# A change to a kernel

A Trainium2 kernel in raw Bass for eight cores. Each change is traced through the code before it is run; then its result is given, and at the end why.

## The inputs

From the reference program:

~~~python
kernel_name = 'mk_seq_postln_d1_jaxref_1024_7baab9'
~~~

The reference program's inputs, by name, type and shape, before any split over the cores:

~~~text
L0_attn_hidden_states: float32 [16, 2048, 1024]
L0_attn_Wq: float32 [1024, 1024]
L0_attn_Wk: float32 [1024, 1024]
L0_attn_Wv: float32 [1024, 2048]
L0_attn_Wg: float32 [1024, 2048]
L0_attn_Wgk1: float32 [1024, 16]
L0_attn_Wgk2: float32 [16, 1024]
L0_attn_bgk2: float32 [1024]
L0_attn_g_norm_w: float32 [512]
L0_attn_Wo: float32 [2048, 1024]
L0_ffn_W_fc: float32 [4096, 1024]
L0_ffn_b_fc: float32 [4096]
L0_ffn_A_fc: float32 [16, 1024]
L0_ffn_B_fc: float32 [4096, 16]
L0_ffn_W_proj: float32 [1024, 4096]
L0_ffn_b_proj: float32 [1024]
L0_ffn_A_proj: float32 [16, 4096]
L0_ffn_B_proj: float32 [1024, 16]
~~~

## The kernel

This version passes the check below. Parts that the changes do not touch are left out, as marked.

~~~python
import contextlib
import math
import numpy as np
import concourse.bass as bass
import concourse.mybir as mybir
from concourse.bass_utils import run_bass_kernel_spmd
F32 = mybir.dt.float32
BF16 = mybir.dt.bfloat16
AF = mybir.ActivationFunctionType
ALU = mybir.AluOpType
AX = mybir.AxisListType
D = 1024
FF = 4096
NT = 8
NTOK = NT * 512
NS = 16 * NT
EPS = 1e-5
MAGIC = 12582912.0
C_NLN16, C_MAGIC, C_NH, C_GNW = 0, 1, 2, 3
# ... lines 20 to 22 left out
C_EL = 28
C_AM = 92
# ... lines 25 to 32 stand in the diff
pe_t1 pe_gk pe_v pe_g pe_kt pe_o pe_kv pe_ot pe_qk pe_lo pe_wo pe_x1t pe_fc pe_pp pe_pj
ve_t1 ve_b ve_scm ve_kt ve_st ve_ogt ve_og ve_q ve_am ve_scl ve_mg ve_ms
ve_wo ve_bn ve_ag ve_xb ve_xt ve_pj ve_b2 ve_a2 ve_y
ac_v ac_g ac_e ac_l ac_eq ac_ss ac_pc ac_mg ac_h ac_xt
# ... lines 37 to 52 left out
T1_AT = {16 * t - 5: t for t in range(1, NT)}
GK_AT = {0: 2, 4: 3}
QK_AT = {2: 1, 6: 2, 10: 3}
for _t in range(1, NT):
    for _h in range(4):
        GK_AT[16 * _t - 4 + _h] = 4 * _t + _h
        QK_AT[16 * _t - 3 + _h] = 4 * _t + _h
P_AMP, P_WO, P_BF, P_BP, P_QF, P_QP, P_END = 32, 64, 80, 84, 85, 117, 149
# ... lines 61 to 73 stand in the diff
def quant_before(g):
    return sum(1 for p in range(P_QF, P_END) if STEP_OF[p] < g)
def qk_before(g):
    return 1 + sum(1 for a in QK_AT if a < g)
def used(p):
    if p < P_WO:
        return "ve_am", p + 1
    if p < P_QF:
        return "ac_pc", p - P_WO + 1
    return "ve_mg", 2 * (p - P_QF + 1)
def stores(p):
    return sum(1 for i in range(p % 2, p + 1, 2) if P_WO <= i < P_BF or i >= P_QF)
def build_program():
    nc = bass.Bass("TRN2", target_bir_lowering=False)
    w = {}
    for name, shape in [
        ("xT", [128, NT * 4096]), ("xin", [NTOK, D]),
        ("Wq", [128, 8192]), ("Wk", [128, 8192]), ("Wv", [128, 16384]), ("Wg", [128, 16384]),
        ("Wgk1", [128, 128]), ("Wgk2", [16, D]), ("bgk2", [1, D]), ("gnw", [128, 4]), ("Wo", [2 * D, D]),
        ("WfcT", [128, 32768]), ("bfc", [128, 32]), ("Afc", [16, D]), ("BfcT", [16, FF]),
        ("WpjT", [128, 32768]), ("bpj", [128, D]), ("Apj", [16, FF]), ("BpjT", [16, D]),
        ("kfc", [128, 3]),
    ]:
        w[name] = nc.dram_tensor(name, shape, F32, kind="ExternalInput").ap()
    kb = nc.dram_tensor("kb", [128, 768], BF16, kind="ExternalInput").ap()
    kone = nc.dram_tensor("kone", [1, 512], BF16, kind="ExternalInput").ap()
    yout = nc.dram_tensor("y", [NTOK, D], F32, kind="ExternalOutput").ap()
    def scratch(name, shape, dt=BF16):
        return nc.dram_tensor(name, shape, dt, kind="Internal").ap()
# ... lines 103 to 108 left out
    wov = w["Wo"].rearrange("(k p) c -> p k c", p=128)
    es = contextlib.ExitStack()
    with es:
        def S_(name, shape, dt=BF16):
            return es.enter_context(nc.sbuf_tensor(name, shape, dt))
# ... lines 114 to 116 left out
        mskT = S_("mskT", [128, 128])
# ... lines 118 to 121 left out
        def col(i, n=1):
            return cols[:, i:i + n]
        def f32(a, n):
            return mem[:, a:a + 2 * n].bitcast(F32)
# ... lines 126 to 132 left out
        xT = [mem[:, 16384 + i * 4096:16384 + (i + 1) * 4096] for i in range(2)]
# ... lines 134 to 137 left out
        gs = [mem[:, 31232 + i * 512:31232 + (i + 1) * 512] for i in range(4)]
        og = [mem[:, 33280 + i * 512:33280 + (i + 1) * 512] for i in range(3)]
# ... lines 140 to 146 stand in the diff
        wo, wfc = wts[:, 0:16384], wts[:, 16384:49152]
        og2 = mem[:, 0:8192]
# ... lines 149 to 152 left out
        bpj = f32(53248, 1024)
        R = [es.enter_context(nc.psum_tensor("r%d" % i, [128, 512], F32)) for i in range(4)]
        O = [es.enter_context(nc.psum_tensor("o%d" % i, [128, 512], F32)) for i in range(2)]
        psc = es.enter_context(nc.psum_tensor("psc", [128, 512], F32))
        pt = es.enter_context(nc.psum_tensor("pt", [128, 1024], BF16))
        PB = [R[2], R[3], O[0], O[1]]
# ... lines 159 to 163 left out
        def x1b(j):
            return og2[:, j * 2048:j * 2048 + 1024]
# ... lines 166 to 200 stand in the diff
                elif P_QF <= p < P_QP:
                    dst = wfc_s[:, (p - P_QF) * 1024:(p - P_QF + 1) * 1024]
                elif p >= P_QP:
                    dst = wpj_s[:, (p - P_QP) * 1024:(p - P_QP + 1) * 1024]
                else:
                    return
                sem, val = used(p)
                e.wait_ge(s[sem], val)
                e.dma_start(out=dst, in_=qb[p % 2]).then_inc(s["qs%d" % (p % 2)], 16)
# ... lines 210 to 216 left out
                            in_=xv[:, 4 * t + j, :]).then_inc(s["x2_%d%d" % (t % 2, j)], 16)
            def load_ring(m):
# ... lines 219 to 230 stand in the diff
                        e.dma_start(out=row[0:1, 0:128], in_=col(C_T1),
                                    allow_slow_non_contiguous=True).then_inc(s["sc_dma"], 16)
                    if g == STEP_OF[p0] + 2:
                        e.wait_ge(s["ve_scl"], 8 * key + 4)
                        e.dma_start(out=col(C_T2), in_=row[0:1, 0:128],
                                    allow_slow_non_contiguous=True).then_inc(s["sc_dma"], 16)
# ... lines 237 to 241 left out
                if g == 116:
                    e.wait_ge(s["pe_qk"], 128)
                    for i in range(2):
                        e.wait_ge(s["qs%d" % i], 16 * stores(P_BF - 2 + i))
                    e.dma_start(out=wo, in_=wo_s[:, :]).then_inc(s["wo_l"], 16)
                if g == 118:
                    e.wait_ge(s["ve_q"], 128)
                    for i in range(4):
                        e.wait_ge(s["so%d" % i], 16 * 4)
                    load_og(0)
            e.wait_ge(s["pe_o"], NS)
# ... lines 253 to 258 stand in the diff
            for i in range(8):
                e.dma_start(out=wfc[:, i * 4096:(i + 1) * 4096],
                            in_=wfc_s[:, i * 4096:(i + 1) * 4096]).then_inc(s["wf%d" % i], 16)
            e.wait_ge(s["pe_lo"], 128)
# ... lines 263 to 286 left out
                for j in range(4):
                    e.wait_ge(s["ys_%d%d" % (i, j)], 16 * (NT // 2))
# ... lines 289 to 295 stand in the diff
                e.dma_start(out=wq[:, h * 2048:(h + 1) * 2048],
                            in_=w["Wq"][:, h * 2048:(h + 1) * 2048]).then_inc(s["wqk%d" % h], 16)
# ... lines 298 to 303 left out
            e.dma_start(out=lor[0:16, 0:1024], in_=w["Afc"][:, :]).then_inc(s["lorl"], 16)
            e.dma_start(out=lor[32:48, 0:4096], in_=w["Apj"][:, :]).then_inc(s["lorl"], 16)
            def state_k(g):
                t, c, h = tch(g)
                e.wait_ge(s["ve_q"], 16 * t + 4 * h + 4)
                if g >= 2:
                    e.wait_ge(s["pe_kt"], g - 1)
                for oo in range(2):
                    o = 2 * h + oo
                    ce = C_EL + (t % 2) * 32 + o * 4 + c
                    kk = e.tensor_scalar(out=ks[g % 2][:, oo * 128:(oo + 1) * 128],
# ... lines 315 to 321 stand in the diff
                    state_k(g + 1)
                if g >= 1:
# ... lines 324 to 327 left out
                    e.tensor_scalar(out=col(C_SSQ + u % 4), in0=col(C_SSQ + u % 4), scalar1=EPS, op0=ALU.add,
                                    scalar2=None).then_inc(s["gp_ms"], 1)
                    e.wait_ge(s["gp_ms"], u + 1)
                    e.tensor_tensor(out=col(C_R + u % 4), in0=col(C_SSQ + u % 4), in1=col(C_NH),
                                    op=ALU.pow).then_inc(s["gp_r"], 1)
                if g % 16 == 1 and g // 16 + 1 < NT:
# ... lines 334 to 337 left out
                    e.dma_start(out=xT[t % 2], in_=w["xT"][:, t * 4096:(t + 1) * 4096]
                                ).then_inc(s["xt%d" % (t % 2)], 16)
            def rstd(n, c0, ag, tmp, done):
                e.wait_ge(s[ag], n)
                e.tensor_scalar(out=lnc[:, c0 + 13:c0 + 14], in0=lnc[:, c0 + 13:c0 + 14], scalar1=EPS, op0=ALU.add,
                                scalar2=None).then_inc(s[tmp], 1)
                e.wait_ge(s[tmp], n)
                e.tensor_tensor(out=lnc[:, c0 + 14:c0 + 15], in0=lnc[:, c0 + 13:c0 + 14], in1=col(C_NH),
                                op=ALU.pow).then_inc(s[done], 1)
            def ln1(t):
# ... lines 348 to 350 left out
                for j in range(4):
# ... lines 352 to 355 left out
                    e.tensor_scalar(out=xj, in0=xj, scalar1=lnc[:, 15 * j + 12:15 * j + 13], op0=ALU.subtract,
                                    scalar2=lnc[:, 15 * j + 14:15 * j + 15], op1=ALU.mult).then_inc(s["gp_xn"], 1)
                    if n == 0:
                        e.wait_ge(s["bpj_l"], 16)
                    e.wait_ge(s["gp_xn"], n + 1)
                    e.tensor_tensor(out=xj, in0=xj, in1=bpj, op=ALU.add).then_inc(s["gp_x1"], 1)
            ln1(0)
            for t in range(NT):
                if t + 1 < NT:
                    ln1(t + 1)
                for j in range(4):
# ... lines 367 to 394 stand in the diff
            gate(1, 0)
# ... lines 396 to 419 stand in the diff
                        e.wait_ge(s["wv%d" % h], 16)
                    for k in range(8):
                        mm = e.matmul(out=R[0][:], lhsT=x0[:, k * 512 + c * 128:k * 512 + (c + 1) * 128],
# ... lines 423 to 432 stand in the diff
                        e.wait_ge(s["wg_%d" % h], 16)
                    for k in range(8):
                        mm = e.matmul(out=R[1][:], lhsT=x0[:, k * 512 + c * 128:k * 512 + (c + 1) * 128],
# ... lines 436 to 456 stand in the diff
                    for d in range(2):
                        b = (2 * h + d) * 512 + c * 128
                        e.matmul(out=psc[:, 0:128], lhsT=ki[:, b:b + 128],
                                 rhs=qg[:, b:b + 128], start=(d == 0), stop=(d == 1))
                    e.wait_ge(s["gp_ks"], g + 1)
                    for d in range(2):
# ... lines 463 to 468 stand in the diff
                    if u >= 2:
                        e.wait_ge(s["ve_og"], u - 1)
                    if prev is not None:
                        e.wait_ge(s["ve_st"], 2 * prev + 2)
# ... lines 473 to 478 left out
                    e.wait_ge(s["ac_v"], u + 1)
                    e.matmul(out=O[u % 2][:], lhsT=scm[u % 4], rhs=vt[u % 3], start=(prev is None),
# ... lines 481 to 498 stand in the diff
                        e.wait_ge(s["ve_ogt"], z)
                    for b in range(4):
                        mm = e.transpose(out=pt[:, b * 128:(b + 1) * 128],
                                         in_=og[z % 3][:, b * 128:(b + 1) * 128], identity=ident[:])
                    mm.then_inc(s["pe_ot"], 1)
                if g in QK_AT:
# ... lines 505 to 546 stand in the diff
                    if i >= 2:
                        e.wait_ge(s["ve_wo"], 8 * t + i - 1)
                    elif t == 0:
                        e.wait_ge(s["ve_mg"], 127 + i)
                        e.wait_ge(s["ac_v" if i == 0 else "ac_g"], NS)
                    else:
                        e.wait_ge(s["ac_h"], 32 * (t - 1) + 31 + i)
                    if t == 0 and i == 0:
                        e.wait_ge(s["wo_l"], 16)
                    if dh == 0:
                        e.wait_ge(s["og2_%d" % j], 16 * (t + 1))
                    for k in range(16):
                        mm = e.matmul(out=R[i % 2][:], lhsT=og2[:, j * 2048 + k * 128:j * 2048 + (k + 1) * 128],
                                      rhs=wo[:, k * 1024 + dh * 512:k * 1024 + (dh + 1) * 512],
                                      start=(k == 0), stop=(k == 15))
                    mm.then_inc(s["pe_wo"], 1)
            def x1_t(t):
                e.wait_ge(s["ve_xb"], 4 * t + 4)
                if t == 0:
                    e.wait_ge(s["ve_ogt"], NS)
                    e.wait_ge(s["ve_kt"], NS)
                for k in range(8):
# ... lines 569 to 571 left out
                    for j in range(4):
                        mm = e.transpose(out=pxt[k % 2][:, j * 128:(j + 1) * 128],
                                         in_=x1b(j)[:, k * 128:(k + 1) * 128], identity=ident[:])
                    mm.then_inc(s["pe_x1t"], 1)
            def proj(t, dh):
                for k in range(32):
                    m = 16 * t + 8 * dh + k // 4
                    if k % 4 == 0:
                        e.wait_ge(s["pr%d" % (m % 4)], 16 * (m // 4 + 1))
                    for j in range(4):
                        if k == 0:
                            if t == 0 and dh == 0:
                                if j < 2:
                                    e.wait_ge(s["ve_st"], 2 * NS - 1 + j)
                                else:
                                    e.wait_ge(s["ve_og"], NS - 3 + j)
                            else:
                                e.wait_ge(s["ve_pj"], 8 * t + 4 * dh - 3 + j)
                        if dh == 0 and j == 0:
                            e.wait_ge(s["ac_h"], 32 * t + k + 1)
                        mm = e.matmul(out=PB[j][:], lhsT=h1[:, k * 512 + j * 128:k * 512 + (j + 1) * 128],
                                      rhs=ring[m % 4][:, (k % 4) * 512:(k % 4 + 1) * 512],
                                      start=(k == 0), stop=(k == 31))
                        if k == 31 and j < 3:
                            mm.then_inc(s["pe_pj"], 1)
                    if k % 4 == 3:
                        mm.then_inc(s["pe_pp"], 1)
            out_proj(0)
            x1_t(0)
            for t in range(NT):
                for o in range(32):
# ... lines 603 to 611 left out
                    for k in range(8):
                        mm = e.matmul(out=R[o % 2][:], lhsT=wfc[:, o * 1024 + k * 128:o * 1024 + (k + 1) * 128],
                                      rhs=x1T[:, k * 512:(k + 1) * 512], start=(k == 0), stop=(k == 7))
                    mm.then_inc(s["pe_fc"], 1)
# ... lines 616 to 618 left out
                if t + 1 < NT:
                    x1_t(t + 1)
# ... lines 621 to 627 stand in the diff
                    if q >= 1:
                        e.wait_ge(s["ve_b"], 2 * q - 1 + oo)
                    e.activation(out=sp[oo], in_=R[2 + oo][:], func=AF.Exp, scale=-1.0).then_inc(s["ac_e"], 1)
                for oo in range(2):
                    e.wait_ge(s["ac_e"], 2 * q + oo + 1)
                    e.activation(out=sp[oo], in_=sp[oo], func=AF.Ln, bias=1.0).then_inc(s["ac_l"], 1)
            def gate_out(q):
                for oo in range(2):
                    o = 2 * (q % 4) + oo
                    ce = C_EL + (q // 4 % 2) * 32 + o * 4
                    i = 2 * (q % 2) + oo
                    e.wait_ge(s["ve_b"], 2 * q + oo + 1)
                    if q >= 2:
                        e.wait_ge(s["ve_q"], 4 * q - 4)
                    if q >= 8:
                        e.wait_ge(s["ve_st"], 2 * (16 * (q // 4 - 1) - 4 + q % 4) + 2)
                    e.activation(out=eq[i], in_=bb[oo], func=AF.Exp, scale=-1.0 / 16.0, bias=col(C_NLN16)
                                 ).then_inc(s["ac_eq"], 1)
# ... lines 646 to 655 stand in the diff
                    e.wait_ge(s["pe_v"], g + 1)
# ... lines 657 to 668 stand in the diff
                        e.wait_ge(s["ac_ss"], u)
                    if u >= 4:
# ... lines 671 to 698 stand in the diff
                    e.wait_ge(s["ve_st"], 2 * NS)
                for k in range(1, 8, 2):
                    e.wait_ge(s["pe_x1t"], 8 * t + k + 1)
                    e.activation(out=x1T[:, k * 512:(k + 1) * 512], in_=pxt[1], func=AF.Copy,
                                 bias=0.0).then_inc(s["ac_xt"], 1)
# ... lines 704 to 706 left out
            for i in range(2):
                e.wait_ge(s["qs%d" % i], 16 * stores(P_END - 2 + i))
            for t in range(NT):
                for o in range(32):
                    e.wait_ge(s["pe_fc"], 32 * t + o + 1)
                    e.activation(out=h1[:, o * 512:(o + 1) * 512], in_=R[o % 2][:], func=AF.Gelu,
                                 scale=col(C_SF), bias=col(C_BFC + o)).then_inc(s["ac_h"], 1)
                if t + 1 < NT:
# ... lines 715 to 721 stand in the diff
                    e.wait_ge(s["pe_gk"], 8 * t)
                e.tensor_copy(out=t1a[0:16, :], in_=R[2][0:16, :]).then_inc(s["ve_t1"], 1)
            def scan(q):
                for oo in range(2):
                    e.wait_ge(s["ac_l"], 2 * q + oo + 1)
                    if q >= 1:
# ... lines 728 to 736 stand in the diff
                        last = 4 * (q % 4) + 3 if q < 8 else 16 * (q // 4) - 4 + q % 4
                        e.wait_ge(s["pe_o"], last + 1)
# ... lines 739 to 745 stand in the diff
                crcp, cs, cr2 = (C_RCPF, C_SF, C_R2F) if key == 0 else (C_RCPP, C_SP, C_R2P)
                if step == 0:
                    e.wait_ge(s["ve_am"], 32 * (key + 1))
                    e.tensor_reduce(out=col(C_T1), in_=col(C_AM + 32 * key, 32), op=ALU.max,
                                    axis=AX.X).then_inc(s["ve_scl"], 1)
                elif step == 2:
                    e.wait_ge(s["sc_dma"], 32 * key + 16)
                    e.tensor_reduce(out=cols[0:1, C_T0:C_T0 + 1], in_=row[0:1, 0:128], op=ALU.max,
                                    axis=AX.X).then_inc(s["ve_scl"], 1)
                    e.wait_ge(s["ve_scl"], v0 + 2)
                    e.memset(row[0:1, 0:128], 1.0).then_inc(s["ve_scl"], 1)
                    e.wait_ge(s["ve_scl"], v0 + 3)
                    e.tensor_scalar(out=row[0:1, 0:128], in0=row[0:1, 0:128], scalar1=cols[0:1, C_T0:C_T0 + 1],
                                    op0=ALU.mult, scalar2=None).then_inc(s["ve_scl"], 1)
                elif step == 4:
                    e.wait_ge(s["sc_dma"], 32 * key + 32)
                    e.tensor_scalar(out=col(cs), in0=col(C_T2), scalar1=1.0 / 127.0, op0=ALU.mult,
                                    scalar2=None).then_inc(s["ve_scl"], 1)
                    e.reciprocal(out=col(C_T0), in_=col(C_T2)).then_inc(s["ve_scl"], 1)
                    e.wait_ge(s["ve_scl"], v0 + 6)
                    e.tensor_scalar(out=col(crcp), in0=col(C_T0), scalar1=127.0, op0=ALU.mult,
                                    scalar2=None).then_inc(s["ve_scl"], 1)
# ... lines 768 to 777 stand in the diff
                    t1_out(T1_AT[g])
                if g < NS:
# ... lines 780 to 782 left out
                        e.wait_ge(s["pe_o"], g - 3)
                    e.tensor_mul(scm[g % 4], psc[:, 0:128], mskT[:]).then_inc(s["ve_scm"], 1)
# ... lines 785 to 791 stand in the diff
                    prev = before(u)
                    for d in range(2):
# ... lines 794 to 796 left out
                        if prev is None:
                            e.tensor_copy(out=sl, in_=R[2 + d][:]).then_inc(s["ve_st"], 1)
                        else:
# ... lines 800 to 805 stand in the diff
                        e.wait_ge(s["so%d" % (z % 4)], 16 * (z // 4))
                    e.tensor_copy(out=ogT[z % 4], in_=pt[:, 0:512]).then_inc(s["ve_ogt"], 1)
                if 0 <= u < NS:
                    e.wait_ge(s["gp_r"], u + 1)
                    if u >= 3:
                        e.wait_ge(s["pe_ot"], u - 2)
# ... lines 812 to 836 stand in the diff
            def norm(n, src, c0, bn, ag):
                for hf in range(2):
                    e.bn_stats(out=lnc[:, c0 + 6 * hf:c0 + 6 * hf + 6],
                               in_=src[:, hf * 512:(hf + 1) * 512]).then_inc(s[bn], 1)
                e.wait_ge(s[bn], 2 * n + 2)
                e.bn_aggr(out=lnc[:, c0 + 12:c0 + 14], in_=lnc[:, c0:c0 + 12]).then_inc(s[ag], 1)
            def ln1(t):
                def to_bf(j):
                    n = 4 * t + j
                    e.wait_ge(s["gp_rs"], n + 1)
                    e.tensor_scalar(out=x1b(j), in0=xr[t % 2][:, j * 1024:(j + 1) * 1024],
                                    scalar1=lnc[:, 15 * j + 12:15 * j + 13], op0=ALU.subtract,
                                    scalar2=lnc[:, 15 * j + 14:15 * j + 15], op1=ALU.mult).then_inc(s["ve_xb"], 1)
                for j in range(4):
                    n = 4 * t + j
                    xj = xr[t % 2][:, j * 1024:(j + 1) * 1024]
                    sem, val = xs(t, j)
                    e.wait_ge(s[sem], val)
                    for dh in range(2):
                        e.wait_ge(s["pe_wo"], 8 * t + 2 * j + dh + 1)
                        e.tensor_tensor(out=xj[:, dh * 512:(dh + 1) * 512], in0=R[dh][:],
                                        in1=xj[:, dh * 512:(dh + 1) * 512], op=ALU.add).then_inc(s["ve_wo"], 1)
# ... lines 859 to 869 left out
            def add_proj(t, dh):
                for j in range(4):
                    xj = xr[t % 2][:, j * 1024 + dh * 512:j * 1024 + (dh + 1) * 512]
                    if j < 3:
                        e.wait_ge(s["pe_pj"], 6 * t + 3 * dh + j + 1)
                    else:
                        e.wait_ge(s["pe_pp"], 16 * t + 8 * dh + 8)
                    e.wait_ge(s["gp_x1"], 4 * t + j + 1)
                    e.scalar_tensor_tensor(out=xj, in0=PB[j][:], scalar=col(C_SP), op0=ALU.mult, in1=xj,
                                           op1=ALU.add).then_inc(s["ve_pj"], 1)
            def ln2(t):
                def finish(j):
# ... lines 882 to 884 left out
                    e.tensor_scalar(out=xj, in0=xj, scalar1=lnc[:, 60 + 15 * j + 12:60 + 15 * j + 13],
                                    op0=ALU.subtract, scalar2=lnc[:, 60 + 15 * j + 14:60 + 15 * j + 15],
# ... lines 887 to 907 left out
def host_constants():
    import ml_dtypes
    bf = ml_dtypes.bfloat16
    kb = np.zeros((128, 768), dtype=bf)
    kb[:, 0:128] = np.eye(128, dtype=np.float32).astype(bf)
    jj, ii = np.meshgrid(np.arange(128), np.arange(128), indexing="ij")
    kb[:, 128:256] = np.where(jj <= ii, np.float32(1.0), 0.0).astype(bf)
    kb[:, 256:768] = np.where(np.arange(512) % 128 == 0, np.float32(0.0), 1.0).astype(bf)[None, :]
    kone = np.ones((1, 512), dtype=bf)
    kfc = np.zeros((128, 3), dtype=np.float32)
    kfc[:, 0] = -math.log(16.0)
    kfc[:, 1] = MAGIC
    kfc[:, 2] = -0.5
    return kb, kone, kfc
def blocks(a, n):
    return np.ascontiguousarray(a.reshape(8, 128, a.shape[1] // n, n).transpose(1, 2, 0, 3)).reshape(128, -1)
def kernel(**inputs):
    kb, kone, kfc = host_constants()
# ... lines 926 to 928 left out
    common = {
# ... lines 930 to 935 left out
        "WfcT": blocks(np.ascontiguousarray(v["L0_ffn_W_fc"].T), 128),
        "bfc": np.ascontiguousarray(v["L0_ffn_b_fc"].reshape(32, 128).T),
        "Afc": np.ascontiguousarray(v["L0_ffn_A_fc"]), "BfcT": np.ascontiguousarray(v["L0_ffn_B_fc"].T),
        "WpjT": np.ascontiguousarray(
            v["L0_ffn_W_proj"].T.reshape(32, 128, 2, 512).transpose(1, 2, 0, 3)).reshape(128, -1),
        "bpj": np.ascontiguousarray(np.broadcast_to(v["L0_ffn_b_proj"].reshape(1, D), (128, D))),
        "Apj": np.ascontiguousarray(v["L0_ffn_A_proj"]), "BpjT": np.ascontiguousarray(v["L0_ffn_B_proj"].T),
        "kb": kb, "kone": kone, "kfc": kfc,
    }
    in_maps = []
    for core in range(8):
# ... lines 947 to 949 left out
        m["xT"] = np.ascontiguousarray(xc.reshape(NT, 512, 8, 128).transpose(3, 0, 2, 1)).reshape(128, -1)
        in_maps.append(m)
    res = run_bass_kernel_spmd(nc, in_maps, core_ids=list(range(8)))
    out = np.concatenate([res.results[c]["y"].reshape(2, 2048, D) for c in range(8)], axis=0)
    return out.astype(np.float32)
~~~

## The check

Each version is built for the chip and then run in the instruction-level simulator with its race detector on. The run must end, and the outputs must be finite and agree with the reference within bounds. A version can fail by a data race, a semaphore race, a deadlock, NaN or inf, wrong values, a read of memory that it has not written, or a refusal by the build. The simulator fills memory that was never written with NaN and refuses most reads of bytes that still belong to an earlier tile. The race detector takes semaphore waits and drains, with what follows from them, as order. Queue order serves between TensorE's matmuls and transposes, except in the row-tile case below; on another engine it does not order a compute instruction's write after an earlier compute instruction's read, whatever the distance. It also counts as data races, when nothing orders them, two engines on one PSUM bank and 32-partition quadrant, reads included; two matmuls from different row tiles of one tiling mode into one bank and quadrant; and two Pool instructions in which different Q7 cores both read or both write the same 16 partitions, the cores being counted from each operand's start partition. A wait on an engine's compute instruction covers its earlier compute instructions. Most reads of SBUF or PSUM bytes last written under another tensor's name are refused, padding included.

## Change 1, to the kernel above

~~~diff
--- before.py
+++ after.py
@@ -25,8 +25,8 @@
 C_BFC = 156
 N_COLS = 188
 SEMS = """
-const wg1 wg2 lorl xt0 xt1 wqk0 wqk1 wqk2 wqk3 wv0 wv1 wv2 wv3 wg_0 wg_1 wg_2 wg_3
-ql0 ql1 qs0 qs1 so0 so1 so2 so3 sc_dma wo_l bpj_l
+const one kfcl mskl wg1 wg2 lorl xta0 xta1 xt0 xt1 wqk0 wqk1 wqk2 wqk3 wv0 wv1 wv2 wv3 wg_0 wg_1 wg_2 wg_3
+ql0 ql1 ql2 qs0 qs1 so0 so1 so2 so3 sc_dma wo_l bpj_l
 wf0 wf1 wf2 wf3 wf4 wf5 wf6 wf7 og2_0 og2_1 og2_2 og2_3
 x2_00 x2_01 x2_02 x2_03 x2_10 x2_11 x2_12 x2_13 ys_00 ys_01 ys_02 ys_03 ys_10 ys_11 ys_12 ys_13
 pr0 pr1 pr2 pr3
@@ -61,13 +61,13 @@
 def piece_steps():
     out = {g: [] for g in range(NS + 2)}
     p = 0
-    for g in range(15, NS):
-        n = 1 + (1 if g >= 16 and g % 16 >= 12 else 0) + (1 if 16 <= g < 48 and g % 16 >= 12 else 0)
-        for _ in range(n):
-            if p < P_END:
+    for g in range(10, NS):
+        top = P_QF if g < NS // 2 else P_END
+        for _ in range(3 if g < NS // 2 and g % 16 >= 12 else 1):
+            if p < top:
                 out[g].append(p)
                 p += 1
-    assert p == P_END
+    assert p == P_END and out[NS // 2] == [P_QF]
     return out
 PIECES = piece_steps()
 STEP_OF = {p: g for g in PIECES for p in PIECES[g]}
@@ -140,7 +140,7 @@
         ogT = [mem[:, 34816 + i * 512:34816 + (i + 1) * 512] for i in range(4)]
         scm = [mem[:, 36864 + i * 128:36864 + (i + 1) * 128] for i in range(4)]
         junk = mem[:, 37376:37888]
-        wst = [f32(37888 + i * 2048, 1024) for i in range(2)]
+        wst = [f32(37888, 1024), f32(39936, 1024), f32(53248, 1024)]
         qb = [mem[:, 41984 + i * 1024:41984 + (i + 1) * 1024] for i in range(2)]
         lor = mem[:, 44032:49152]
         wgk2, t1a, msk0 = mem[:, 49152:50176], mem[:, 50176:50688], mem[:, 50688:51200]
@@ -166,35 +166,34 @@
         block = es.enter_context(nc.Block())
         @block.sync
         def _(e):
+            e.dma_start(out=t1a[16:17, :], in_=kone[:, :]).then_inc(s["one"], 16)
+            e.dma_start(out=col(C_NLN16, 3), in_=w["kfc"][:, :]).then_inc(s["kfcl"], 16)
+            e.dma_start(out=msk0, in_=kb[:, 256:768]).then_inc(s["mskl"], 16)
+            e.dma_start(out=mskT[:], in_=kb[:, 128:256]).then_inc(s["const"], 16)
             e.dma_start(out=ident[:], in_=kb[:, 0:128]).then_inc(s["const"], 16)
-            e.dma_start(out=mskT[:], in_=kb[:, 128:256]).then_inc(s["const"], 16)
-            e.dma_start(out=msk0, in_=kb[:, 256:768]).then_inc(s["const"], 16)
-            e.dma_start(out=col(C_NLN16, 3), in_=w["kfc"][:, :]).then_inc(s["const"], 16)
             e.dma_start(out=col(C_GNW, 4), in_=w["gnw"][:, :]).then_inc(s["const"], 16)
             e.dma_start(out=col(C_BFC, 32), in_=w["bfc"][:, :]).then_inc(s["const"], 16)
-            e.dma_start(out=t1a[16:17, :], in_=kone[:, :]).then_inc(s["const"], 16)
-            e.dma_start(out=bpj, in_=w["bpj"][:, :]).then_inc(s["bpj_l"], 16)
             def load_piece(p):
                 if p >= P_END:
                     return
-                if p >= 2:
-                    sem, val = used(p - 2)
+                if p >= 3:
+                    sem, val = used(p - 3)
                     e.wait_ge(s[sem], val)
                 if p < P_AMP:
-                    dst, src = wst[p % 2], w["WfcT"][:, p * 1024:(p + 1) * 1024]
+                    dst, src = wst[p % 3], w["WfcT"][:, p * 1024:(p + 1) * 1024]
                 elif p < P_WO:
-                    dst, src = wst[p % 2], w["WpjT"][:, (p - P_AMP) * 1024:(p - P_AMP + 1) * 1024]
+                    dst, src = wst[p % 3], w["WpjT"][:, (p - P_AMP) * 1024:(p - P_AMP + 1) * 1024]
                 elif p < P_BF:
-                    dst, src = wst[p % 2], wov[:, p - P_WO, :]
+                    dst, src = wst[p % 3], wov[:, p - P_WO, :]
                 elif p < P_BP:
-                    dst, src = wst[p % 2][0:16, :], w["BfcT"][:, (p - P_BF) * 1024:(p - P_BF + 1) * 1024]
+                    dst, src = wst[p % 3][0:16, :], w["BfcT"][:, (p - P_BF) * 1024:(p - P_BF + 1) * 1024]
                 elif p < P_QF:
-                    dst, src = wst[p % 2][32:48, :], w["BpjT"][:, :]
+                    dst, src = wst[p % 3][32:48, :], w["BpjT"][:, :]
                 elif p < P_QP:
-                    dst, src = wst[p % 2], w["WfcT"][:, (p - P_QF) * 1024:(p - P_QF + 1) * 1024]
+                    dst, src = wst[p % 3], w["WfcT"][:, (p - P_QF) * 1024:(p - P_QF + 1) * 1024]
                 else:
-                    dst, src = wst[p % 2], w["WpjT"][:, (p - P_QP) * 1024:(p - P_QP + 1) * 1024]
-                e.dma_start(out=dst, in_=src).then_inc(s["ql%d" % (p % 2)], 16)
+                    dst, src = wst[p % 3], w["WpjT"][:, (p - P_QP) * 1024:(p - P_QP + 1) * 1024]
+                e.dma_start(out=dst, in_=src).then_inc(s["ql%d" % (p % 3)], 16)
             def store_piece(p):
                 if P_WO <= p < P_BF:
                     dst = wo_s[:, (p - P_WO) * 1024:(p - P_WO + 1) * 1024]
@@ -219,12 +218,12 @@
                 e.dma_start(out=ring[m % 4],
                             in_=wpj_s[:, (m % 16) * 2048:(m % 16 + 1) * 2048]).then_inc(s["pr%d" % (m % 4)], 16)
             for g in range(NS + 2):
-                if g == 12:
-                    load_piece(0)
-                    load_piece(1)
+                if g == 8:
+                    for p in range(3):
+                        load_piece(p)
                 for p in PIECES[g]:
                     store_piece(p)
-                    load_piece(p + 2)
+                    load_piece(p + 3)
                 for key, p0 in ((0, P_AMP - 1), (1, P_WO - 1)):
                     if g == STEP_OF[p0] + 1:
                         e.wait_ge(s["ve_scl"], 8 * key + 1)
@@ -253,6 +252,9 @@
             e.wait_ge(s["gp_ks"], NS)
             for j in range(4):
                 load_x(0, j)
+            sem, val = used(P_END - 1)
+            e.wait_ge(s[sem], val)
+            e.dma_start(out=bpj, in_=w["bpj"][:, :]).then_inc(s["bpj_l"], 16)
             e.wait_ge(s["pe_g"], NS)
             for i in range(2):
                 e.wait_ge(s["qs%d" % i], 16 * stores(P_END - 2 + i))
@@ -289,7 +291,9 @@
         @block.gpsimd
         def _(e):
             e.dma_start(out=wgk1[:], in_=w["Wgk1"][:, :]).then_inc(s["wg1"], 16)
-            e.dma_start(out=xT[0], in_=w["xT"][:, 0:4096]).then_inc(s["xt0"], 16)
+            for i in range(2):
+                e.dma_start(out=xT[0][:, i * 2048:(i + 1) * 2048],
+                            in_=w["xT"][:, i * 2048:(i + 1) * 2048]).then_inc(s["xta%d" % i], 16)
             e.dma_start(out=wgk2[0:16, :], in_=w["Wgk2"][:, :]).then_inc(s["wg2"], 16)
             e.dma_start(out=wgk2[16:17, :], in_=w["bgk2"][:, :]).then_inc(s["wg2"], 16)
             for h in range(4):
@@ -315,7 +319,7 @@
                                          in0=ki[:, o * 512 + c * 128:o * 512 + (c + 1) * 128],
                                          scalar1=col(ce), op0=ALU.mult, scalar2=None)
                 kk.then_inc(s["gp_ks"], 1)
-            e.wait_ge(s["const"], 112)
+            e.wait_ge(s["kfcl"], 16)
             state_k(0)
             for g in range(NS + 1):
                 if g + 1 < NS:
@@ -367,28 +371,50 @@
                     rstd(4 * t + j + 1, 60 + 15 * j, "ve_a2", "gp_v2", "gp_r2")
         @block.tensor
         def _(e):
-            e.wait_ge(s["const"], 112)
             def low_rank(t):
-                e.wait_ge(s["xt%d" % (t % 2)], 16 * (t // 2 + 1))
+                if t > 0:
+                    e.wait_ge(s["xt%d" % (t % 2)], 16 * ((t + 1) // 2))
                 for k in range(8):
+                    if t == 0 and k % 4 == 0:
+                        e.wait_ge(s["xta%d" % (k // 4)], 16)
                     mm = e.matmul(out=R[2][0:16, :], lhsT=wgk1[:, k * 16:(k + 1) * 16],
                                   rhs=xT[t % 2][:, k * 512:(k + 1) * 512], start=(k == 0), stop=(k == 7))
                 mm.then_inc(s["pe_t1"], 1)
             def gate(q, oo):
                 o = 2 * (q % 4) + oo
+                e.wait_ge(s["ve_t1"], q // 4 + 1)
                 e.matmul(out=R[2 + oo][:], lhsT=wgk2[0:17, o * 128:(o + 1) * 128], rhs=t1a[0:17, :],
                          start=True, stop=True).then_inc(s["pe_gk"], 1)
             def q_or_k(q, i):
                 t, o = q // 4, 2 * (q % 4) + i % 2
                 wt = wq if i < 2 else wk
+                if i >= 2:
+                    e.wait_ge(s["ve_q"], 4 * q + i - 1)
                 for k in range(8):
-                    mm = e.matmul(out=R[i][:], lhsT=wt[:, o * 1024 + k * 128:o * 1024 + (k + 1) * 128],
+                    mm = e.matmul(out=R[i % 2][:], lhsT=wt[:, o * 1024 + k * 128:o * 1024 + (k + 1) * 128],
                                   rhs=xT[t % 2][:, k * 512:(k + 1) * 512], start=(k == 0), stop=(k == 7))
                 mm.then_inc(s["pe_qk"], 1)
+            def lora(p, hf):
+                n = p - P_QF
+                if n == 0:
+                    e.wait_ge(s["lorl"], 32)
+                    e.wait_ge(s["ac_pc"], P_QF - P_WO)
+                if p < P_QP:
+                    for k in range(4 * hf, 4 * hf + 4):
+                        mm = e.matmul(out=R[hf][:, (k % 4) * 128:(k % 4 + 1) * 128],
+                                      lhsT=lor[0:16, k * 128:(k + 1) * 128],
+                                      rhs=lor[0:16, 1024 + n * 128:1024 + (n + 1) * 128],
+                                      start=True, stop=True)
+                else:
+                    dh, k = (p - P_QP) // 16, 2 * ((p - P_QP) % 16) + hf
+                    mm = e.matmul(out=R[hf][:], lhsT=lor[32:48, k * 128:(k + 1) * 128],
+                                  rhs=lor[32:48, 4096 + dh * 512:4096 + (dh + 1) * 512],
+                                  start=True, stop=True)
+                mm.then_inc(s["pe_lo"], 1)
             e.wait_ge(s["wg1"], 16)
             low_rank(0)
             e.wait_ge(s["wg2"], 32)
-            e.wait_ge(s["ve_t1"], 1)
+            e.wait_ge(s["one"], 16)
             gate(0, 0)
             gate(0, 1)
             e.wait_ge(s["ac_e"], 1)
@@ -396,24 +422,22 @@
             e.wait_ge(s["ac_e"], 2)
             gate(1, 1)
             e.wait_ge(s["wqk0"], 32)
-            q_or_k(0, 0)
-            q_or_k(0, 1)
-            e.wait_ge(s["ac_e"], 3)
-            q_or_k(0, 2)
-            e.wait_ge(s["ac_e"], 4)
-            q_or_k(0, 3)
+            for i in range(4):
+                q_or_k(0, i)
+            e.wait_ge(s["const"], 64)
             for g in range(NS + 2):
                 u, z = g - 1, g - 2
                 nq, nl = qk_before(g), quant_before(g)
                 qk_last = g == 0 or g - 1 in QK_AT
                 lo_last = g > 0 and nl > quant_before(g - 1)
+                lo_now = g >= NS // 2 and g < NS
                 if g < NS:
                     t, c, h = tch(g)
                     x0 = xT[t % 2]
-                    if lo_last:
+                    if qk_last:
+                        e.wait_ge(s["ve_q"], 4 * nq - 1)
+                    elif lo_last:
                         e.wait_ge(s["ve_mg"], 2 * nl - 1)
-                    elif qk_last:
-                        e.wait_ge(s["ve_q"], 4 * nq - 3)
                     else:
                         e.wait_ge(s["ac_v"], g)
                     if t == 0 and c == 0:
@@ -423,10 +447,20 @@
                                       rhs=wv[:, h * 4096 + k * 512:h * 4096 + (k + 1) * 512],
                                       start=(k == 0), stop=(k == 7))
                     mm.then_inc(s["pe_v"], 1)
-                    if lo_last:
+                    if g in T1_AT:
+                        e.wait_ge(s["ve_st"], 2 * z + 1)
+                        low_rank(T1_AT[g])
+                    if g in GK_AT and g not in QK_AT:
+                        for oo in range(2):
+                            if g > 0:
+                                e.wait_ge(s["ve_st"], 2 * z + 1 + oo)
+                            else:
+                                e.wait_ge(s["ac_e"], 3 + oo)
+                            gate(GK_AT[g], oo)
+                    if qk_last:
+                        e.wait_ge(s["ve_q"], 4 * nq)
+                    elif lo_last:
                         e.wait_ge(s["ve_mg"], 2 * nl)
-                    elif qk_last:
-                        e.wait_ge(s["ve_q"], 4 * nq - 2)
                     else:
                         e.wait_ge(s["ac_g"], g)
                     if t == 0 and c == 0:
@@ -436,21 +470,6 @@
                                       rhs=wg[:, h * 4096 + k * 512:h * 4096 + (k + 1) * 512],
                                       start=(k == 0), stop=(k == 7))
                     mm.then_inc(s["pe_g"], 1)
-                if g in T1_AT:
-                    if qk_last:
-                        e.wait_ge(s["ve_q"], 4 * nq - 1)
-                    else:
-                        e.wait_ge(s["ve_st"], 2 * z + 1)
-                    low_rank(T1_AT[g])
-                if g in GK_AT:
-                    for oo in range(2):
-                        if qk_last:
-                            e.wait_ge(s["ve_q"], 4 * nq - 1 + oo)
-                        else:
-                            e.wait_ge(s["ve_st"], 2 * z + 1 + oo)
-                        e.wait_ge(s["ve_t1"], GK_AT[g] // 4 + 1)
-                        gate(GK_AT[g], oo)
-                if g < NS:
                     e.wait_ge(s["ve_q"], 16 * t + 4 * h + 4)
                     if g >= 1:
                         e.wait_ge(s["ve_kt"], g)
@@ -463,6 +482,9 @@
                         mm = e.transpose(out=pkt[:, d * 128:(d + 1) * 128],
                                          in_=ks[g % 2][:, d * 128:(d + 1) * 128], identity=ident[:])
                     mm.then_inc(s["pe_kt"], 1)
+                    if lo_now:
+                        e.wait_ge(s["ac_v"], g + 1)
+                        lora(PIECES[g][0], 0)
                 if 0 <= u < NS:
                     tu, cu, hu = tch(u)
                     prev = before(u)
@@ -481,18 +503,19 @@
                              stop=True).then_inc(s["pe_o"], 1)
                     e.wait_ge(s["ve_kt"], u + 1)
                     for d in range(2):
-                        if g in GK_AT:
+                        if g in GK_AT and g not in QK_AT:
                             e.wait_ge(s["ac_e"], 2 * GK_AT[g] + d + 1)
                         elif g in T1_AT and d == 0:
                             e.wait_ge(s["ve_t1"], T1_AT[g] + 1)
-                        elif qk_last:
-                            e.wait_ge(s["ve_q"], 4 * nq - 1 + d)
-                        elif u == 0:
-                            e.wait_ge(s["ac_e"], 2 * GK_AT[0] + d + 1)
+                        elif u in GK_AT and (u in QK_AT or u == 0):
+                            e.wait_ge(s["ac_e"], 2 * GK_AT[u] + d + 1)
                         else:
                             e.wait_ge(s["ve_st"], 2 * u - 1 + d)
                         e.matmul(out=R[2 + d][:], lhsT=kt[u % 2][:, d * 128:(d + 1) * 128], rhs=vt[u % 3],
                                  start=True, stop=True).then_inc(s["pe_kv"], 1)
+                if lo_now:
+                    e.wait_ge(s["ac_g"], g + 1)
+                    lora(PIECES[g][0], 1)
                 if z >= 0:
                     e.wait_ge(s["ve_og"], z + 1)
                     if z >= 1:
@@ -505,42 +528,16 @@
                     q = QK_AT[g]
                     if q < 4:
                         e.wait_ge(s["wqk%d" % q], 32)
-                    e.wait_ge(s["ac_v"], g + 1)
-                    q_or_k(q, 0)
-                    e.wait_ge(s["ac_g"], g + 1)
-                    q_or_k(q, 1)
-                    e.wait_ge(s["ve_st"], 2 * u + 1)
-                    q_or_k(q, 2)
-                    e.wait_ge(s["ve_st"], 2 * u + 2)
-                    q_or_k(q, 3)
-                first = True
-                for p in PIECES[g]:
-                    if p < P_QF:
-                        continue
-                    n = p - P_QF
-                    if p == P_QF:
-                        e.wait_ge(s["lorl"], 32)
-                        e.wait_ge(s["ac_pc"], P_QF - P_WO)
-                    for hf in range(2):
-                        if not first:
-                            e.wait_ge(s["ve_mg"], 2 * n - 1 + hf)
-                        elif g in QK_AT:
-                            e.wait_ge(s["ve_q"], 4 * qk_before(g + 1) - 3 + hf)
-                        else:
-                            e.wait_ge(s["ac_v" if hf == 0 else "ac_g"], g + 1)
-                        if p < P_QP:
-                            for k in range(4 * hf, 4 * hf + 4):
-                                mm = e.matmul(out=R[hf][:, (k % 4) * 128:(k % 4 + 1) * 128],
-                                              lhsT=lor[0:16, k * 128:(k + 1) * 128],
-                                              rhs=lor[0:16, 1024 + n * 128:1024 + (n + 1) * 128],
-                                              start=True, stop=True)
-                        else:
-                            dh, k = (p - P_QP) // 16, 2 * ((p - P_QP) % 16) + hf
-                            mm = e.matmul(out=R[hf][:], lhsT=lor[32:48, k * 128:(k + 1) * 128],
-                                          rhs=lor[32:48, 4096 + dh * 512:4096 + (dh + 1) * 512],
-                                          start=True, stop=True)
-                        mm.then_inc(s["pe_lo"], 1)
-                    first = False
+                    for i in range(4):
+                        if i < 2 and lo_now:
+                            e.wait_ge(s["ve_mg"], 2 * (PIECES[g][0] - P_QF) + 1 + i)
+                        elif i < 2:
+                            e.wait_ge(s["ac_v" if i == 0 else "ac_g"], g + 1)
+                        if i == 2 and g in GK_AT:
+                            for oo in range(2):
+                                e.wait_ge(s["ve_st"], 2 * u + 1 + oo)
+                                gate(GK_AT[g], oo)
+                        q_or_k(q, i)
             def out_proj(t):
                 for i in range(8):
                     j, dh = i // 2, i % 2
@@ -621,7 +618,6 @@
                 proj(t, 1)
         @block.scalar
         def _(e):
-            e.wait_ge(s["const"], 112)
             def gate_in(q):
                 for oo in range(2):
                     e.wait_ge(s["pe_gk"], 2 * q + oo + 1)
@@ -646,10 +642,12 @@
                     e.activation(out=ek[i], in_=bb[oo], func=AF.Exp, scale=1.0 / 16.0).then_inc(s["ac_eq"], 1)
                     e.activation(out=col(ce, 4), in_=bb[oo].rearrange("p (c n) -> p c n", n=128)[:, :, 127],
                                  func=AF.Exp, scale=-1.0 / 16.0).then_inc(s["ac_eq"], 1)
+            e.wait_ge(s["kfcl"], 16)
             gate_in(0)
             gate_out(0)
             gate_in(1)
             gate_out(1)
+            e.wait_ge(s["const"], 64)
             for g in range(NS + 1):
                 u = g - 1
                 if g < NS:
@@ -657,12 +655,15 @@
                     if g >= 3:
                         e.wait_ge(s["pe_kv"], 2 * (g - 3) + 2)
                     e.activation(out=vt[g % 3], in_=R[0][:], func=AF.Copy, bias=0.0).then_inc(s["ac_v"], 1)
+                if g in GK_AT and g not in QK_AT:
+                    gate_in(GK_AT[g])
+                if g < NS:
                     e.wait_ge(s["pe_g"], g + 1)
                     if g >= 4:
                         e.wait_ge(s["ve_og"], g - 3)
                     e.activation(out=gs[g % 4], in_=R[1][:], func=AF.Silu).then_inc(s["ac_g"], 1)
-                if g in GK_AT:
-                    gate_in(GK_AT[g])
+                if u in GK_AT:
+                    gate_out(GK_AT[u])
                 if u >= 0:
                     e.wait_ge(s["pe_o"], u + 1)
                     if u >= 1:
@@ -671,28 +672,27 @@
                         e.wait_ge(s["gp_r"], u - 3)
                     e.activation(out=junk, in_=O[u % 2][:], func=AF.Square, scale=1.0 / math.sqrt(512.0),
                                  accum_out=col(C_SSQ + u % 4)).then_inc(s["ac_ss"], 1)
-                if g in GK_AT:
-                    gate_out(GK_AT[g])
-                for p in PIECES[g]:
-                    if p < P_WO:
-                        continue
-                    e.wait_ge(s["ql%d" % (p % 2)], 16 * (p // 2 + 1))
+                if g in GK_AT and g in QK_AT:
+                    gate_in(GK_AT[g])
+                for p in [p for p in PIECES[g] if P_WO <= p < P_QF] + [p for p in PIECES[g + 1] if p >= P_QF]:
+                    e.wait_ge(s["ql%d" % (p % 3)], 16 * (p // 3 + 1))
                     if p < P_BF:
                         if stores(p) > 1:
                             e.wait_ge(s["qs%d" % (p % 2)], 16 * (stores(p) - 1))
-                        e.activation(out=qb[p % 2], in_=wst[p % 2], func=AF.Copy,
+                        e.activation(out=qb[p % 2], in_=wst[p % 3], func=AF.Copy,
                                      scale=col(C_GNW + (p - P_WO) % 4)).then_inc(s["ac_pc"], 1)
                     elif p < P_BP:
                         e.wait_ge(s["ve_scl"], 8)
                         b = 1024 + (p - P_BF) * 1024
-                        e.activation(out=lor[0:16, b:b + 1024], in_=wst[p % 2][0:16, :], func=AF.Copy,
+                        e.activation(out=lor[0:16, b:b + 1024], in_=wst[p % 3][0:16, :], func=AF.Copy,
                                      scale=cols[0:16, C_R2F:C_R2F + 1]).then_inc(s["ac_pc"], 1)
                     elif p < P_QF:
                         e.wait_ge(s["ve_scl"], 16)
-                        e.activation(out=lor[32:48, 4096:5120], in_=wst[p % 2][32:48, :], func=AF.Copy,
+                        e.activation(out=lor[32:48, 4096:5120], in_=wst[p % 3][32:48, :], func=AF.Copy,
                                      scale=cols[32:48, C_R2P:C_R2P + 1]).then_inc(s["ac_pc"], 1)
                     else:
-                        e.activation(out=wst[p % 2], in_=wst[p % 2], func=AF.Identity, bias=col(C_MAGIC),
+                        e.wait_ge(s["ve_scl"], 16)
+                        e.activation(out=wst[p % 3], in_=wst[p % 3], func=AF.Identity, bias=col(C_MAGIC),
                                      scale=col(C_RCPF if p < P_QP else C_RCPP)).then_inc(s["ac_mg"], 1)
             def x1_t(t):
                 if t == 0:
@@ -715,7 +715,6 @@
                     x1_t(t + 1)
         @block.vector
         def _(e):
-            e.wait_ge(s["const"], 112)
             def t1_out(t):
                 e.wait_ge(s["pe_t1"], t + 1)
                 if t >= 1:
@@ -728,9 +727,11 @@
                         e.wait_ge(s["ac_eq"], 6 * (q - 1) + 3 * oo + 3)
                     e.tensor_tensor_scan(out=bb[oo], data0=msk0, data1=sp[oo], initial=0.0, op0=ALU.mult,
                                          op1=ALU.add).then_inc(s["ve_b"], 1)
-            def q_k_out(q):
+            def q_k_out(q, also):
                 for i in range(4):
                     o, oo = 2 * (q % 4) + i % 2, i % 2
+                    if i == 2 and also is not None:
+                        scan(also)
                     e.wait_ge(s["pe_qk"], 4 * q + i + 1)
                     e.wait_ge(s["ac_eq"], 6 * q + 3 * oo + 2)
                     if i == 0 and q >= 4:
@@ -739,7 +740,7 @@
                         e.wait_ge(s["gp_ks"], last + 1)
                     dst = qg if i < 2 else ki
                     ex = eq if i < 2 else ek
-                    e.tensor_tensor(out=dst[:, o * 512:(o + 1) * 512], in0=R[i][:], in1=ex[2 * (q % 2) + oo],
+                    e.tensor_tensor(out=dst[:, o * 512:(o + 1) * 512], in0=R[i % 2][:], in1=ex[2 * (q % 2) + oo],
                                     op=ALU.mult).then_inc(s["ve_q"], 1)
             def scales(key, n, step):
                 v0 = 8 * key
@@ -768,10 +769,21 @@
                     e.tensor_scalar(out=col(cr2), in0=col(C_T0), scalar1=254.0, op0=ALU.mult,
                                     scalar2=None).then_inc(s["ve_scl"], 1)
                     e.wait_ge(s["ve_scl"], v0 + 8)
+            def merge(p, hf):
+                n = p - P_QF
+                e.wait_ge(s["ac_mg"], n + 1)
+                if hf == 0 and stores(p) > 1:
+                    e.wait_ge(s["qs%d" % (p % 2)], 16 * (stores(p) - 1))
+                e.wait_ge(s["pe_lo"], 2 * n + hf + 1)
+                e.scalar_tensor_tensor(out=qb[p % 2][:, hf * 512:(hf + 1) * 512],
+                                       in0=wst[p % 3][:, hf * 512:(hf + 1) * 512], scalar=MAGIC,
+                                       op0=ALU.subtract, in1=R[hf][:], op1=ALU.add).then_inc(s["ve_mg"], 1)
             t1_out(0)
+            e.wait_ge(s["mskl"], 16)
             scan(0)
             scan(1)
-            q_k_out(0)
+            q_k_out(0, None)
+            e.wait_ge(s["const"], 64)
             for g in range(NS + 2):
                 u, z = g - 1, g - 2
                 if g in T1_AT:
@@ -785,7 +797,9 @@
                     if g >= 2:
                         e.wait_ge(s["pe_kv"], 2 * g - 2)
                     e.tensor_copy(out=kt[g % 2], in_=pkt).then_inc(s["ve_kt"], 1)
-                if g in GK_AT:
+                if g >= NS // 2 and g < NS:
+                    merge(PIECES[g][0], 0)
+                if g in GK_AT and g not in QK_AT:
                     scan(GK_AT[g])
                 if 0 <= u < NS:
                     tu, cu, hu = tch(u)
@@ -800,6 +814,8 @@
                             e.scalar_tensor_tensor(out=sl, in0=sl, scalar=col(C_EL + (tu % 2) * 32 + o * 4 + cu),
                                                    op0=ALU.mult, in1=R[2 + d][:],
                                                    op1=ALU.add).then_inc(s["ve_st"], 1)
+                if g >= NS // 2 and g < NS:
+                    merge(PIECES[g][0], 1)
                 if z >= 0:
                     e.wait_ge(s["pe_ot"], z + 1)
                     if z >= 4:
@@ -812,25 +828,12 @@
                     e.scalar_tensor_tensor(out=og[u % 3], in0=O[u % 2][:], scalar=col(C_R + u % 4), op0=ALU.mult,
                                            in1=gs[u % 4], op1=ALU.mult).then_inc(s["ve_og"], 1)
                 if g in QK_AT:
-                    q_k_out(QK_AT[g])
+                    q_k_out(QK_AT[g], GK_AT[g] if g in GK_AT else None)
                 for p in PIECES[g]:
                     if p < P_WO:
-                        e.wait_ge(s["ql%d" % (p % 2)], 16 * (p // 2 + 1))
-                        e.tensor_reduce(out=col(C_AM + p), in_=wst[p % 2], op=ALU.max, axis=AX.X,
+                        e.wait_ge(s["ql%d" % (p % 3)], 16 * (p // 3 + 1))
+                        e.tensor_reduce(out=col(C_AM + p), in_=wst[p % 3], op=ALU.max, axis=AX.X,
                                         apply_absolute_value=True).then_inc(s["ve_am"], 1)
-                    elif p >= P_QF:
-                        n = p - P_QF
-                        if n == 0:
-                            e.wait_ge(s["ve_scl"], 16)
-                        e.wait_ge(s["ac_mg"], n + 1)
-                        if stores(p) > 1:
-                            e.wait_ge(s["qs%d" % (p % 2)], 16 * (stores(p) - 1))
-                        for hf in range(2):
-                            e.wait_ge(s["pe_lo"], 2 * n + hf + 1)
-                            e.scalar_tensor_tensor(out=qb[p % 2][:, hf * 512:(hf + 1) * 512],
-                                                   in0=wst[p % 2][:, hf * 512:(hf + 1) * 512], scalar=MAGIC,
-                                                   op0=ALU.subtract, in1=R[hf][:],
-                                                   op1=ALU.add).then_inc(s["ve_mg"], 1)
                 for key, p0 in ((0, P_AMP - 1), (1, P_WO - 1)):
                     if STEP_OF[p0] <= g <= STEP_OF[p0] + 2:
                         scales(key, 32, 2 * (g - STEP_OF[p0]))
~~~

### Trace

1. The hunks in order.
   - SEMS: `const` splits into `const one kfcl mskl`; `xta0 xta1` and `ql2` are new.
   - `piece_steps`: pieces start at g=10, and quant pieces are one per step from g=64.
   - `wst`: three slots, the third at column 53248, which is also `bpj`.
   - Sync: constants reordered, loads run three ahead, `bpj` loaded late.
   - Pool: xT[0] arrives in two halves; the wait becomes `kfcl`.
   - PE: `q_or_k` uses R0/R1 only; `gate` and `low_rank` sit between V and G; `lora` is split in halves; gates also sit inside the QK block.
   - ACT: `gate_in`/`gate_out` move, and quant pieces run one step early.
   - VE: `q_k_out(q, also)` and `merge(p, hf)`.

2. Pieces. g=10,11 give 2; 12–15 give 12 (14); 16–27 reach 26; 28–31 reach 38; 47 reaches 62; 59 reaches 74; 60–62 take 74–82; 63 takes 83,84 (cap 85). g=64 takes 85, and g=127 takes 148. Both parts of the assert hold. STEP_OF[31]=29 and STEP_OF[63]=49. ACT reads `PIECES[g + 1]` up to 129, and the key range is NS+2=130.

3. Slots. Load p+3 waits `used(p)`, and the consumer of p waited `16 * (p // 3 + 1)` on its `ql`. One load per semaphore is therefore in flight, as the Trainium skill's DMA page asks for a shared count. Quant piece 85: ACT step 63 waits ql1; load 88 waits ve_mg 2 from VE step 64, and ACT needs 88 only at step 66. `qb` keeps parity 2 and its `qs` wait is in `merge` at hf 0, ahead of both halves.

4. `bpj` over wst[2]: can the load overwrite piece 146? `store_piece(148)` and the new wait both need ve_mg 128, and each merge follows `ac_mg`. Pool reads bpj after `bpj_l` 16. All of it is under the name `mem`.

5. Constants. `one` covers t1a row 16 before `gate`; `kfcl` covers C_NLN16, C_MAGIC and C_NH for ACT and Pool; `mskl` covers msk0 before `scan(0)`. `const` now has mskT, ident, gnw and bfc: 4×16=64, the value awaited. xT: t=1 waits xt1 16, t=2 xt0 16, t=3 xt1 32, which fits xt0 losing its first load. Each half holds k=0..3 or 4..7, and the wait is at k%4==0.

6. R0/R1. After a QK step the last writes are i=2,3, awaited as `4 * nq - 1` and `4 * nq`. Within one, i=2 waits `4 * q + 1`, the read of i=0. With quant, lora(0) waits `ac_v` g+1, lora(1) `ac_g` g+1, QK waits ve_mg 2n+1+i, and the next V waits 2nl-1. At g=109, QK follows lora, and the `qk_last` branch at g=110 comes first, which is right. `out_proj(0)` waits ve_mg 127 and 128. The change of lora from row tile 0 to 32 at g=96 has V and the merge wait between.

7. R2/R3. g=11: low_rank waits ve_st 2z+1=19, the read of kv(9); kv(10) d=0 waits ve_t1. g=12: gate(4) waits 21,22; kv(11) waits ac_e 9,10. g=13: kv(12) waits ve_st 23,24; gate(5) waits 25,26. g=14: u=13 is in both tables, so kv waits ac_e 11,12. g=16: kv(15) waits ac_e 15,16. g=17 returns to ve_st. g=1: u=0 waits ac_e 5,6. g=5: u=4 is only in GK_AT, and kv(3) came later, so ve_st is right. When kv waits ac_e, `ve_st, 2 * prev + 2` still orders the state.

8. Does moving `gate_out` one step later deadlock? At g=13 ACT does V, G, gate_out(4) (scan(4), VE step 12), Square, then gate_in(5). PE emits q_or_k 0 and 1, then gate(5), then needs ve_q 17. VE gives 17 and 18, then scan(5) needs ac_l from gate_in(5), which has its pe_gk. scan(5) also needs `ac_eq` of gate_out(4), already issued. gate_out(6) at ACT 15 waits ve_q 20 from VE 13; gate_out(7) at ACT 16 waits 24 from VE 14. No cycle appears.

9. The third activation of each gate_out writes C_EL, but `q_k_out` waits only `6 * q + 3 * oo + 2`. Can Pool read C_EL early? Formerly the `ac_v` wait of the later step covered it; now gate_out(4) comes after ac_g in step 13. For q=4,5,6 the `also` scan waits ac_l of the next gate_in, later on ACT, before ve_q 4q+3. For q=7, at g=16, `also` is None, so no such scan covers count 48. Its first reader is state_k(19), at Pool g=18. At g=17 Pool adds EPS to C_SSQ of u=16; the wait for that Square lies in lines left out, though the passing code must order this read after ACT's accumulation. That Square is ACT step 17, after gate_out(7), and a wait covers earlier ACT work. Early heads: q=0 is covered by scan(1), q=1..3 by `ac_v` of later steps.

10. The same question at the tail: gate_out(31) reads bb at ACT step 112, and `load_og(0)` at g=118 may overwrite that area after ve_q 128. By then sync has waited ve_mg for g=117, whose merge waited `ac_mg` from ACT step 116. Covered.

11. Scales. VE at step 50 waits sc_dma; sync at 50 first waits ac_pc 1 for store 64. ACT step 50 needs PE step 50, which needs VE through step 49 or the early part of 50. No cycle. For key 0, VE does pieces 32–34 before `scales`, so the loads at sync g=30 clear.

12. VE merge order. merge(0) follows the kt copy and PE's lora(0) follows kt; merge(1) follows the state update and lora(1) follows kv. ac_mg was made one ACT step earlier. `ac_pc` 21 and `lorl` 32 are reached before n=0. t1_out at g=16t-5 waits pe_gk 8t, and gate 4t-1 is issued by g=16t-17 (g=4 for t=1).

13. Forecast: every moved access found an ordering wait. The riskiest is Pool's read of C_EL for q=7, closed by Pool's earlier dependence on the Square of u=16, with its wait line unprinted. A pass is the likely result; a data race would be the next possibility.

Verdict before the run: it passes the check (chance of passing: 86 in 100).

### Result

The version passed the check. It also gave the right result on a Trainium2 chip.

## Why change 1 passed

A near version failed with a semaphore race:

~~~text
SemaphoreRace: Activation (I-16471) waits for semaphore $100 const >= 32, which can be met by SP (I-47) (incremented it to 16), SP (I-48) (incremented it to 32) and also by SP (I-51) (incremented it to 80), SP (I-52) (incremented it to 96): on hardware the wait may pass after either.
~~~

From that version to this one:

~~~diff
--- before.py
+++ after.py
@@ -26,5 +26,5 @@
 N_COLS = 188
 SEMS = """
-const one wg1 wg2 lorl xta0 xta1 xt0 xt1 wqk0 wqk1 wqk2 wqk3 wv0 wv1 wv2 wv3 wg_0 wg_1 wg_2 wg_3
+const one kfcl mskl wg1 wg2 lorl xta0 xta1 xt0 xt1 wqk0 wqk1 wqk2 wqk3 wv0 wv1 wv2 wv3 wg_0 wg_1 wg_2 wg_3
 ql0 ql1 ql2 qs0 qs1 so0 so1 so2 so3 sc_dma wo_l bpj_l
 wf0 wf1 wf2 wf3 wf4 wf5 wf6 wf7 og2_0 og2_1 og2_2 og2_3
@@ -168,6 +168,6 @@
         def _(e):
             e.dma_start(out=t1a[16:17, :], in_=kone[:, :]).then_inc(s["one"], 16)
-            e.dma_start(out=col(C_NLN16, 3), in_=w["kfc"][:, :]).then_inc(s["const"], 16)
-            e.dma_start(out=msk0, in_=kb[:, 256:768]).then_inc(s["const"], 16)
+            e.dma_start(out=col(C_NLN16, 3), in_=w["kfc"][:, :]).then_inc(s["kfcl"], 16)
+            e.dma_start(out=msk0, in_=kb[:, 256:768]).then_inc(s["mskl"], 16)
             e.dma_start(out=mskT[:], in_=kb[:, 128:256]).then_inc(s["const"], 16)
             e.dma_start(out=ident[:], in_=kb[:, 0:128]).then_inc(s["const"], 16)
@@ -320,5 +320,5 @@
                                          scalar1=col(ce), op0=ALU.mult, scalar2=None)
                 kk.then_inc(s["gp_ks"], 1)
-            e.wait_ge(s["const"], 96)
+            e.wait_ge(s["kfcl"], 16)
             state_k(0)
             for g in range(NS + 1):
@@ -425,5 +425,5 @@
             for i in range(4):
                 q_or_k(0, i)
-            e.wait_ge(s["const"], 96)
+            e.wait_ge(s["const"], 64)
             for g in range(NS + 2):
                 u, z = g - 1, g - 2
@@ -643,10 +643,10 @@
                     e.activation(out=col(ce, 4), in_=bb[oo].rearrange("p (c n) -> p c n", n=128)[:, :, 127],
                                  func=AF.Exp, scale=-1.0 / 16.0).then_inc(s["ac_eq"], 1)
-            e.wait_ge(s["const"], 32)
+            e.wait_ge(s["kfcl"], 16)
             gate_in(0)
             gate_out(0)
             gate_in(1)
             gate_out(1)
-            e.wait_ge(s["const"], 96)
+            e.wait_ge(s["const"], 64)
             for g in range(NS + 1):
                 u = g - 1
@@ -780,8 +780,9 @@
                                        op0=ALU.subtract, in1=R[hf][:], op1=ALU.add).then_inc(s["ve_mg"], 1)
             t1_out(0)
-            e.wait_ge(s["const"], 96)
+            e.wait_ge(s["mskl"], 16)
             scan(0)
             scan(1)
             q_k_out(0, None)
+            e.wait_ge(s["const"], 64)
             for g in range(NS + 2):
                 u, z = g - 1, g - 2
~~~

The version holds because every wait on the split constants asks for a semaphore's whole total. The kfc load, which brings `C_NLN16` for `gate_out`, now counts on `kfcl`, and ACT waits `e.wait_ge(s["kfcl"], 16)`: one DMA, one count of 16. `const` keeps mskT, ident, gnw and bfc, 4×16=64, and ACT waits for 64 before its loop.

In the near version kfc, msk0 and those four shared `const`, total 96, and ACT waited for 32, meaning the first two. The message says that 32 can be met by I-47 and I-48 (to 16 and 32) and also by I-51 and I-52 (to 80 and 96). By source order these are likely kfc and msk0, and gnw and bfc.

The Trainium skill's DMA page gives the rule: completion is not FIFO per issuing engine, and DMAs in flight that share a semaphore can fill each other's count. ACT could then have read `C_NLN16` before kfc landed. A chip run of the near version: not run. The kernel before change 1 was safe because its engines waited for 112, the total of its seven constant loads.

The trace in hindsight. The forecast was right. Step 5 decided it: `kfcl` covers the kfc columns and `const` is awaited at its total, 4×16=64. It did not say that a partial wait on a semaphore shared by loads with no order between them would fail, and step 13 ranked the `C_EL` read as riskier.



Step 9 rested on left-out lines: Pool's wait before its `C_SSQ` read and the map `tch`. Step 10 rested on the unprinted place of `bb`. The simulator pass settles both for the race detector; for the chip there is only one right result. The deadlock questions of steps 8 and 11 are settled, since both runs ended.

To carry over. When several DMAs in flight count on one semaphore and a change moves a consumer's wait earlier, check that the wait asks for the full total of those DMAs; a load needed sooner needs its own semaphore, unless the loads that its wait does not count are ordered after it or after the wait.
